# A change to a kernel

A Trainium2 kernel in raw Bass. Each change is traced through the code before it is run; then its result is given, and at the end why.

## The inputs

The reference program's inputs, by name, type and shape:

~~~text
x: float32 [3125, 256]
src: int32 [100000]
dst: int32 [100000]
L0_gnn_w_in: float32 [256, 256]
L0_gnn_b_in: float32 [256]
L0_gnn_ln1_g: float32 [2, 256]
L0_gnn_ln1_b: float32 [2, 256]
L0_gnn_ln2_g: float32 [2, 256]
L0_gnn_ln2_b: float32 [2, 256]
L0_gnn_wq: float32 [2, 256, 256]
L0_gnn_bq: float32 [2, 256]
L0_gnn_wk: float32 [2, 256, 256]
L0_gnn_bk: float32 [2, 256]
L0_gnn_wv: float32 [2, 256, 256]
L0_gnn_bv: float32 [2, 256]
L0_gnn_wo: float32 [2, 256, 256]
L0_gnn_bo: float32 [2, 256]
L0_gnn_w1: float32 [2, 256, 1024]
L0_gnn_b1: float32 [2, 1024]
L0_gnn_w2: float32 [2, 1024, 256]
L0_gnn_b2: float32 [2, 256]
L0_ffn_Wr: float32 [256, 8]
L0_ffn_br: float32 [8]
L0_ffn_W1: float32 [8, 256, 512]
L0_ffn_b1: float32 [8, 512]
L0_ffn_W2: float32 [8, 512, 256]
L0_ffn_b2: float32 [8, 256]
L0_ffn_gamma: float32 [256]
L0_ffn_beta: float32 [256]
~~~

## The kernel

This version passes the check below. Parts that the changes do not touch are left out, as marked.

~~~python
from contextlib import ExitStack
import concourse.bass as bass
from concourse import mybir
ALU = mybir.AluOpType
ACT = mybir.ActivationFunctionType
AX = mybir.AxisListType
F32 = mybir.dt.float32
BF16 = mybir.dt.bfloat16
I32 = mybir.dt.int32
U32 = mybir.dt.uint32
N, D, E = 3125, 256, 100000
H, DH = 8, 32
LAYERS, FFN = 2, 1024
NEXP, FE, TOPK = 8, 512, 2
# ... lines 15 to 17 left out
TN = 125
NT = N // TN
BT = 5
NBATCH = NT // BT
BLK = 512
NBLK = -(-E // BLK)
CH = BLK // P
VG = 4
NG = -(-(NBLK + NT - 1) // VG)
NG += -(NG - 2) % 3
NV = NG * VG
GC = VG * CH
NC = NV * CH
HV = NV // 2
LB = NBLK // 2
BIG = 1e30
ROW = 2 * D
WOFF = D - 2 * H
WCOL = D + 2 * H
QC = D + H
# ... lines 38 to 42 left out
def hold(eng, sem, value, passed):
    eng.wait_ge(sem, value)
    eng.sem_inc(passed, 1)
class Steps:
    def __init__(self, sem, base=0):
        self.sem, self.base, self.n = sem, base, 0
    def did(self, ins):
        ins.then_inc(self.sem, 1)
        self.n += 1
        return self.n
    def sync(self, eng, n=None):
        eng.wait_ge(self.sem, self.base + (self.n if n is None else n))
PASSES = {
    "in": ["norm", "turn", "proj", "norm", "turn", "qkv"],
    "mid": ["agg", "turn", "proj", "norm", "turn", "mlp", "norm", "turn", "qkv"],
    "last": ["agg", "turn", "proj", "norm", "turn", "mlp", "norm"],
    "moe": ["take", "turn", "mlp", "norm"],
}
def count(kind, *names):
    return sum(s in names for s in PASSES[kind])
PREP_IND = 16
# ... lines 64 to 70 stand in the diff
        def sb(name, shape, dt=F32):
            return ctx.enter_context(nc.sbuf_tensor(name, shape, dt))
        def sem(name):
            return ctx.enter_context(nc.semaphore(name))
        def scratch(name, shape, dt=F32):
            return nc.dram_tensor(name, shape, dt, kind="Internal").ap()
        src_rows = scratch("src_rows", [NBLK + 1, BLK], I32)
        dst_rows = scratch("dst_rows", [NBLK + 1, BLK], I32)
        key_line = scratch("key_line", [1, NC * P + 2])
        dl_line = scratch("dl_line", [1, NC * P], BF16)
        pen_f = scratch("pen_f", [1, NC * P + P], BF16)
        pen_b = scratch("pen_b", [1, NC * P], BF16)
        kv_table = scratch("kv_table", [N, ROW])
        kv_table2 = scratch("kv_table2", [N, ROW])
        h_dram = scratch("h_dram", [N, D])
        ring = sb("ring", [P, RING])
        acc = sb("acc", [TN, NT * WCOL])
        qs = sb("qs", [TN, NT * 3 * QC], BF16)
# ... lines 89 to 126 left out
        small = sb("small", [P, 64])
        stat = sb("stat", [TN, BT, 6])
        mv = sb("mv", [TN, BT, 2])
        rs = sb("rs", [TN, BT])
        exp_ix = sb("exp_ix", [1, 2], I32)
        o = 0
        def part(n, p=P):
            nonlocal o
            v = ring[0:p, o:o + n]
            o += n
            return v
        up_T = part(FFN // P * BT * TN).rearrange("p (f n) -> p f n", f=FFN // P)
        kv_b = part(BT * ROW, TN).rearrange("p (j c) -> p j c", j=BT)
        tok = part(BT * D, TN).rearrange("p (j c) -> p j c", j=BT)
        tok_T = part(2 * BT * TN).rearrange("p (a n) -> p a n", a=2)
        qf = part(BT * QC, TN).rearrange("p (j c) -> p j c", j=BT)
# ... lines 143 to 148 stand in the diff
        w_down = part(FFN // P * D).rearrange("p (f n) -> p f n", f=FFN // P)
        row_qkv, row_sq, row_down = part(3 * D, 1), part(D, 1), part(D, 1)
        assert o <= RING
        o = 0
        e_i = part(2 * 2 * BLK, HV).rearrange("p (a m e) -> p a m e", a=2, m=2)
        e_src = part(2 * BLK, HV).rearrange("p (m e) -> p m e", m=2)
        e_dst = part(2 * BLK, HV).rearrange("p (m e) -> p m e", m=2)
        e_val = part(2 * BLK, HV).rearrange("p (m e) -> p m e", m=2)
        e_key = part(2 * BLK, HV).rearrange("p (m e) -> p m e", m=2)
        e_dl = part(2 * BLK, HV).rearrange("p (m e) -> p m e", m=2)
        e_prev = part(2 * BLK, HV).rearrange("p (m e) -> p m e", m=2)
        e_next = part(2 * BLK, HV).rearrange("p (m e) -> p m e", m=2)
# ... lines 161 to 171 left out
        bank = [ctx.enter_context(nc.psum_tensor(f"bank{i}", [P, 512], F32)) for i in range(8)]
        b_q, b_ss, b_acc, b_ch, b_p, b_hot = bank[0:2], bank[2], bank[3:5], bank[5], bank[6], bank[7]
        hot_T = b_hot[:, 0:CH * P // 2].bitcast(BF16).rearrange("p (c e) -> p c e", c=CH)
        chunk = ring[:, :].rearrange("p (g c w) -> p g c w", g=SLOTS, c=GC)
        acc_t = acc[:, :].rearrange("p (t w) -> p t w", t=NT)
        iota_v = part(NV)
        ind = part(2 * NV, LB).rearrange("p (a v) -> p a v", a=2)
        assert o <= RING
        S = {n: sem(n) for n in (
            "sp_passed", "pool_passed", "dve_passed", "pool_const", "pads", "edges_in", "edges_copied", "last_in", "prep", "prep_pe", "blocks", "keys", "penalties",
            "prep_done", "edges_over", "rows_in", "lines_out", "lines_in", "turned_rows",
            "w_in_dma", "w_pe", "w_dve", "w_step", "kv_out", "h_out", "out_done", "pass_over",
            "tab0", "tab1", "tab2", "hot_turned", "hot_copied", "onehot", "q_ready", "q_used", "score", "ss_ready", "ss_copied",
            "ch_dve", "ch_pe", "ch_act", "ix_staged", "w_ready", "d_ready", "agg", "agg_used", "edge_step", "route",
# ... lines 186 to 192 stand in the diff
        PASS_NO = {"in": 0, "mid": 1, "last": 2, "moe": 3}
        b2_rows = x_in[0:1, 0:TOPK, :]
        MLP_CUT = ((0, 3 * TN), (3 * TN, 2 * TN))
        def tiles_of(engine, visit, n):
            _, t = nc.values_load_multi_w_load_instructions(
                t_row[0:1, bass.ds(visit, n)], engines=[engine], min_val=0, max_val=NT - 1,
                skip_runtime_bounds_check_because="t_row is a count cut off at NT - 1")
            return t
        def in_slots(eng, group):
            for k in range(SLOTS):
                group(k, k, True)
# ... lines 204 to 218 left out
        vec, ten, sca, gps, syn = nc.vector, nc.tensor, nc.scalar, nc.gpsimd, nc.sync
        @block.sync
        def _(sp):
            sp.dma_start(o_load.bitcast(I32), A["src"].rearrange("(p c) -> p c", p=TN)).then_inc(S["edges_in"], 16)
            sp.dma_start(o_load2.bitcast(I32), A["dst"].rearrange("(p c) -> p c", p=TN)).then_inc(S["edges_in"], 16)
# ... lines 224 to 227 left out
            sp.dma_start(li[LB - 1:LB, 1:2], A["dst"].rearrange("(a e) -> a e", a=1)[:, E - 1:E]).then_inc(S["last_in"], 16)
# ... lines 229 to 239 left out
            sp.dma_start(key_line[:, 0:1], small[0:1, 10:11]).then_inc(S["lines_out"], 16)
            sp.dma_start(key_line[:, NC * P + 1:NC * P + 2], small[0:1, 10:11]).then_inc(S["lines_out"], 16)
# ... lines 242 to 257 left out
            def load_w(kind, layer):
# ... lines 259 to 262 left out
                else:
                    todo += [(w_sq[:, :, :], A["L0_gnn_wo"][layer].rearrange("(a p) n -> p a n", p=P)),
# ... lines 265 to 268 left out
                             (row_down[:, :], A["L0_gnn_b2"][layer:layer + 1, :]),
                             (g_col[:, 2, :], A["L0_gnn_ln2_g"][layer].rearrange("(a p) -> p a", p=P)),
                             (g_col[:, 3, :], A["L0_gnn_ln2_b"][layer].rearrange("(a p) -> p a", p=P))]
                if kind in ("in", "mid"):
                    nl = 0 if kind == "in" else layer + 1
                    for i, n in enumerate("qkv"):
                        todo += [(w_qkv[:, :, i * D:(i + 1) * D], A[f"L0_gnn_w{n}"][nl].rearrange("(a p) n -> p a n", p=P)),
                                 (row_qkv[:, i * D:(i + 1) * D], A[f"L0_gnn_b{n}"][nl:nl + 1, :])]
                    todo += [(g_col[:, 0, :], A["L0_gnn_ln1_g"][nl].rearrange("(a p) -> p a", p=P)),
                             (g_col[:, 1, :], A["L0_gnn_ln1_b"][nl].rearrange("(a p) -> p a", p=P))]
                for o_, i_ in todo:
# ... lines 280 to 294 stand in the diff
                            sp.dma_start(kv_out.rearrange("(t p) c -> p t c", p=TN)[:, bass.ds(it * BT + j, 1), :],
# ... lines 296 to 308 stand in the diff
                        hold(sp, S["agg"], k * VG + (layer * NV - (SLOTS - 1) * VG), S["sp_passed"])
                    t = S[f"tab{slot}"]
                    for hh in range(H):
                        for d, line in ((0, pen_f), (1, pen_b)):
                            sp.dma_start(pens[hh * GC:(hh + 1) * GC, slot, d, :],
                                         line[:, bass.ds(k * (GC * P), GC * P)].rearrange("a (c e) -> (a c) e", e=P)).then_inc(t, 16)
                    sp.dma_start(dt[:, slot, :], dl_line[:, bass.ds(k * (GC * P), GC * P)].to_broadcast([TN, GC * P])).then_inc(t, 16)
                in_slots(sp, group)
            sp.wait_ge(S["prep_done"], 1)
            load_w("in", 0)
            kv_in = kv_out = kv_table
# ... lines 320 to 324 left out
            kv_out = kv_table2
            dense("mid")
            kv_in = kv_table2
# ... lines 328 to 334 left out
            sp.dma_start(w_qkv[:, 0, 0:2 * NEXP].rearrange("p (a n) -> p a n", a=2), A["L0_ffn_Wr"].rearrange("(a p) n -> p a n", p=P)).then_inc(r, 16)
            sp.dma_start(row_qkv[:, 0:NEXP], A["L0_ffn_br"].rearrange("(a n) -> a n", a=1)).then_inc(r, 16)
            sp.dma_start(row_qkv[:, D:2 * D], A["L0_ffn_gamma"].rearrange("(a n) -> a n", a=1)).then_inc(r, 16)
            sp.dma_start(row_qkv[:, 2 * D:3 * D], A["L0_ffn_beta"].rearrange("(a n) -> a n", a=1)).then_inc(r, 16)
            sp.wait_ge(S["chosen"], 1)
            f = FE // P
            for i in range(TOPK):
                ex = sp.value_load(exp_ix[0:1, i:i + 1], min_val=0, max_val=NEXP - 1)
                sp.dma_start(w_up[:, :, i * FE:(i + 1) * FE], A["L0_ffn_W1"].rearrange("x (a p) n -> p (x a) n", p=P)[:, bass.ds(ex * 2, 2), :]).then_inc(r, 16)
                sp.dma_start(up_bias[:, i * f:(i + 1) * f], A["L0_ffn_b1"].rearrange("x (f p) -> p (x f)", p=P)[:, bass.ds(ex * f, f)]).then_inc(r, 16)
                sp.dma_start(w_down[:, i * f:(i + 1) * f, :], A["L0_ffn_W2"].rearrange("x (f p) n -> p (x f) n", p=P)[:, bass.ds(ex * f, f), :]).then_inc(r, 16)
                sp.dma_start(b2_rows[:, i, :], A["L0_ffn_b2"][bass.ds(ex, 1), :]).then_inc(r, 16)
            dense("moe")
        @block.gpsimd
        def _(pool):
            c = S["pool_const"]
            gps.iota(iota_f[:, :], pattern=[[1, P]], base=0, channel_multiplier=0, allow_small_or_imprecise_dtypes=True).then_inc(c, 1)
            gps.iota(iota_p[:, :], pattern=[[0, 1]], base=0, channel_multiplier=1, allow_small_or_imprecise_dtypes=True).then_inc(c, 1)
            gps.iota(iota_v, pattern=[[1, NV]], base=0, channel_multiplier=0, allow_small_or_imprecise_dtypes=True).then_inc(c, 1)
# ... lines 354 to 359 left out
            for a, rows in enumerate((src_rows, dst_rows)):
                for m in range(2):
                    gps.indirect_dma_start(out=e_i[:, a, m, :].bitcast(I32), out_offset=None, in_=rows,
                                           in_offset=bass.IndirectOffsetOnAxis(ap=small[0:HV, 12 + m:13 + m].bitcast(U32), axis=0)).then_inc(S["rows_in"], 16)
            def dense(kind):
                s, n_norm = PS[kind], count(kind, "norm")
                with pool.Fori(0, NBATCH) as it:
                    for k in range(n_norm):
                        hold(pool, s["stat"], it * (n_norm * BT) + (k + 1) * BT, S["pool_passed"])
                        gps.tensor_scalar(rs[:, :], mv[:, :, 1], EPS, 1.0, ALU.add, ALU.mult).then_inc(s["rs_step"], 1)
                        hold(pool, s["rs_step"], it * n_norm + k + 1, S["pool_passed"])
                        gps.tensor_tensor(rs[:, :], rs[:, :], half[0:TN, :], ALU.pow).then_inc(s["rs_ready"], 1)
            def gathers(layer):
                def group(k, slot, first):
                    if not first:
                        hold(pool, S["agg"], k * VG + (layer * NV - (SLOTS - 1) * VG - VG + 1), S["pool_passed"])
                    gps.tensor_copy(stage_ix[:, slot, :], src_ix[:, bass.ds(k * GC, GC)]).then_inc(S["ix_staged"], 1)
                    hold(pool, S["ix_staged"], k + (layer * NG + 1), S["pool_passed"])
                    for cc in range(GC):
                        if cc and cc % CH == 0 and not first:
                            hold(pool, S["agg"], k * VG + (layer * NV - SLOTS * VG + cc // CH + 1), S["pool_passed"])
                        gps.indirect_dma_start(out=chunk[:, slot, cc, :], out_offset=None, in_=table,
                                               in_offset=bass.IndirectOffsetOnAxis(ap=stage_ix[:, slot, cc:cc + 1], axis=0)).then_inc(gath[slot][cc // CH], 16)
                in_slots(pool, group)
            dense("in")
            pool.wait_ge(S["kv_out"], NT * 16)
            pool.wait_ge(S["pass_over"], 1)
            pool.wait_ge(S["h_out"], NBATCH * 16)
# ... lines 388 to 390 left out
            pool.wait_ge(S["kv_out"], 2 * NT * 16)
            pool.wait_ge(S["pass_over"], 2)
            pool.wait_ge(S["h_out"], 2 * NBATCH * 16)
# ... lines 394 to 398 left out
        def _(pe):
# ... lines 400 to 402 left out
            for m in range(2):
                for j in range(2):
                    mm = ten.matmul(bank[1][0:HV, m:m + 1], ind[:, j, m * HV:(m + 1) * HV], ones[0:LB, 0:1], start=(j == 0), stop=(j == 1))
            mm.then_inc(S["prep_pe"], 1)
            pe.wait_ge(S["pool_const"], 5)
            pe.wait_ge(S["penalties"], 1)
            for a, t in enumerate((e_src, e_next)):
                for m in range(2):
                    for j in range(CH):
                        mm = ten.transpose(bank[2 + 2 * a + m][:, j * HV:(j + 1) * HV], t[:, m, j * P:(j + 1) * P], ident[0:HV, 0:HV])
            mm.then_inc(S["turned_rows"], 1)
            ten.transpose(bank[0][0:H, 256:256 + P], lane_h[:, :], ident[:, :]).then_inc(S["turned_rows"], 1)
            def fold(kind):
                pe.wait_ge(S["w_in_dma"], 16 * W_TOTAL[kind])
                mm = None
                if kind in ("in", "mid"):
                    for c0, c1, b in ((0, 512, bank[4]), (512, 768, bank[5])):
                        for a in range(2):
                            mm = ten.matmul(b[0:1, 0:c1 - c0], g_col[:, 1, a:a + 1], w_qkv[:, a, c0:c1], start=(a == 0), stop=(a == 1))
                if kind in ("mid", "last"):
                    for f in range(FFN // P):
                        for a in range(2):
                            mm = ten.matmul(bank[6][:, f:f + 1], w_up[:, a, f * P:(f + 1) * P], g_col[:, 3, a:a + 1], start=(a == 0), stop=(a == 1))
                mm.then_inc(S["w_pe"], 1)
            def dense(kind):
                s = PS[kind]
                n_turn, n_mm = count(kind, "turn") * BT, count(kind, "proj", "mlp", "qkv") * BT
                n_used = count(kind, "proj", "mlp") * BT
                n_mlp = FFN // P * 2
                with pe.Fori(0, NBATCH) as it:
                    turn = used = kvc = 0
                    for stage in PASSES[kind]:
                        if stage == "turn":
                            for j in range(BT):
                                pe.wait_ge(s["tok"], it * n_turn + turn + j + 1)
                                if j >= 2:
                                    pe.wait_ge(s["evac"], it * n_turn + turn + j - 1)
                                for a in range(2):
                                    mm = ten.transpose(bank[j % 2][:, a * TN:(a + 1) * TN], tok[:, j, a * P:(a + 1) * P], ident[0:TN, 0:TN])
                                mm.then_inc(s["turned"], 1)
                            turn += BT
                        elif stage == "proj":
                            for j in range(BT):
                                pe.wait_ge(s["evac"], it * n_turn + turn - BT + j + 1)
                                if j >= 3:
                                    pe.wait_ge(s["used"], it * n_used + used + j - 2)
                                o_ = bank[4 + j % 3][0:TN, 0:D]
                                ten.matmul(o_, ones[0:1, 0:TN], row_sq[:, :], start=True, stop=False)
                                for a in range(2):
                                    mm = ten.matmul(o_, tok_T[:, a, j * TN:(j + 1) * TN], w_sq[:, a, :], start=False, stop=(a == 1))
                                mm.then_inc(s["mm"], 1)
                            used += BT
                        elif stage == "mlp":
                            pe.wait_ge(s["evac"], it * n_turn + turn)
                            for n in range(n_mlp):
                                f, (c0, cn) = n // 2, MLP_CUT[n % 2]
                                if n >= 4:
                                    pe.wait_ge(s["gelu"], it * n_mlp + n - 3)
                                for a in range(2):
                                    mm = ten.matmul(bank[n % 4][:, 0:cn], w_up[:, a, f * P:(f + 1) * P], tok_T[:, a, c0:c0 + cn], start=(a == 0), stop=(a == 1))
                                mm.then_inc(s["up"], 1)
                            pe.wait_ge(s["gelu"], it * n_mlp + n_mlp)
                            for j in range(BT):
                                if j >= 3:
                                    pe.wait_ge(s["used"], it * n_used + used + j - 2)
                                o_ = bank[4 + j % 3][0:TN, 0:D]
                                ten.matmul(o_, ones[0:1, 0:TN], row_down[:, :], start=True, stop=False)
                                for f in range(FFN // P):
                                    mm = ten.matmul(o_, up_T[:, f, j * TN:(j + 1) * TN], w_down[:, f, :], start=False, stop=(f == FFN // P - 1))
                                mm.then_inc(s["mm"], 1)
                            used += BT
                        elif stage == "qkv":
                            for j in range(BT):
                                pe.wait_ge(s["evac"], it * n_turn + turn - BT + j + 1)
                                if j >= 2:
                                    pe.wait_ge(s["kvc"], it * BT + j - 1)
                                for c0, c1, b in ((0, 512, bank[4 + 2 * (j % 2)]), (512, 768, bank[5 + 2 * (j % 2)])):
                                    ten.matmul(b[0:TN, 0:c1 - c0], ones[0:1, 0:TN], row_qkv[:, c0:c1], start=True, stop=False)
                                    for a in range(2):
                                        mm = ten.matmul(b[0:TN, 0:c1 - c0], tok_T[:, a, j * TN:(j + 1) * TN], w_qkv[:, a, c0:c1], start=False, stop=(a == 1))
                                mm.then_inc(s["mm"], 1)
            def edges(layer):
                def queries(k, slot, t, pairs, first=False):
# ... lines 486 to 490 left out
                    for b in pairs:
                        if not (first and b < 2):
                            pe.wait_ge(S["q_used"], gk * (GC // 2) + b - 1)
                        for cc in (2 * b, 2 * b + 1):
                            hot = dt[:, slot, cc * P:(cc + 1) * P]
                            for p3 in range(3):
                                mm = ten.matmul(b_q[b % 2][:, cc % 2 * D:(cc % 2 + 1) * D], hot, qs[:, bass.ds(t[b // 2] * (3 * QC) + p3 * QC, D)], start=(p3 == 0), stop=(p3 == 2))
                            for p3 in range(3):
                                mm = ten.matmul(b_ss[:, cc * H:(cc + 1) * H], hot, qs[:, bass.ds(t[b // 2] * (3 * QC) + (p3 * QC + D), H)], start=(p3 == 0), stop=(p3 == 2))
                        mm.then_inc(S["q_ready"], 1)
                def turn_hot(k, slot, v, first):
                    if not (first and v == 0):
                        pe.wait_ge(S["hot_copied"], k * VG + (layer * NV + v))
                    for c4 in range(CH):
                        cc = v * CH + c4
                        mm = ten.transpose(hot_T[:, c4, 0:TN], dt[:, slot, cc * P:(cc + 1) * P], ident_b[0:TN, 0:TN])
                    mm.then_inc(S["hot_turned"], 1)
                def maxima(k, n):
                    pe.wait_ge(S["ch_dve"], (k + layer * NG) * CH_DVE + {1: C_SP, 2: C_ENDS, 3: C_XY}[n])
                    if n == 1:
                        mm = ten.transpose(b_ch[:, 0:P], sp_e[:, :, :].rearrange("p h c -> p (h c)"), ident[:, :])
                    elif n == 2:
                        mm = ten.matmul(b_ch[0:H, 128:160], lane_h[:, :], ends[:, :, :].rearrange("p a c -> p (a c)"), start=True, stop=True)
                    else:
                        mm = ten.matmul(b_ch[:, 160:192], lane_hT[:, :], flows, start=True, stop=True)
                    mm.then_inc(S["ch_pe"], 1)
                def step(k, slot, turn, first, left):
# ... lines 518 to 525 left out
                    def sums(v):
# ... lines 527 to 530 left out
                        for c4 in range(CH):
                            cc = v * CH + c4
                            mm = ten.matmul(b_acc[v % 2][0:TN, 0:WCOL], dhot[:, cc, :], chunk[:, slot, cc, WOFF:ROW], start=(c4 == 0), stop=(c4 == CH - 1))
# ... lines 534 to 582 left out
            for a in range(2):
                for t in range(NT):
                    mm = ten.matmul(bank[0][:, a:a + 1], acc_t[:, t, a * P:(a + 1) * P], ones[0:TN, 0:1], start=(t == 0), stop=(t == NT - 1))
            mm.then_inc(S["route_pe"], 1)
            pe.wait_ge(S["route_dma"], 64)
            pe.wait_ge(S["route"], R_MEAN)
            for a in range(2):
                mm = ten.matmul(bank[1][0:1, 0:NEXP], small[:, a:a + 1], w_qkv[:, 0, a * NEXP:(a + 1) * NEXP], start=(a == 0), stop=(a == 1))
            mm.then_inc(S["route_pe"], 1)
            ten.matmul(bank[7][0:TN, :], ones[0:1, 0:TN], row_qkv[:, D:3 * D], start=True, stop=True).then_inc(S["route_pe"], 1)
            pe.wait_ge(S["route"], R_TOPW)
            ten.matmul(bank[2][:, 0:TOPK], ones[0:1, :], small[0:1, 62:64], start=True, stop=True).then_inc(S["route_pe"], 1)
# ... lines 595 to 597 left out
        def _(act):
            def dense(kind):
                s = PS[kind]
                n_turn, n_mm = count(kind, "turn") * BT, count(kind, "proj", "mlp", "qkv") * BT
                n_mlp = FFN // P * 2
                with act.Fori(0, NBATCH) as it:
                    turn = mm = 0
                    for stage in PASSES[kind]:
                        if stage == "turn":
                            for j in range(BT):
                                act.wait_ge(s["turned"], it * n_turn + turn + j + 1)
                                sca.activation(tok_T[:, :, j * TN:(j + 1) * TN], bank[j % 2][:, 0:2 * TN].rearrange("p (a n) -> p a n", a=2), ACT.Copy).then_inc(s["evac"], 1)
                            turn += BT
                        elif stage == "mlp":
                            for n in range(n_mlp):
                                f, (c0, cn) = n // 2, MLP_CUT[n % 2]
# ... lines 614 to 619 stand in the diff
                                sca.activation(qf[:, j, 0:D], b0[0:TN, 0:D], ACT.Copy)
# ... lines 621 to 630 stand in the diff
                def copy_self(k, slot):
                    act.wait_ge(S["q_ready"], (k + layer * NG) * (GC // 2) + GC // 2)
                    sca.activation(ss_e[:, slot, :, :].rearrange("p h c -> p c h"), b_ss[:, 0:P].rearrange("p (c h) -> p c h", h=H), ACT.Copy).then_inc(S["ss_copied"], 1)
                def step(k, slot, turn, first, left):
                    gk = k + layer * NG
                    def copy_hot(v):
                        act.wait_ge(S["hot_turned"], gk * VG + v + 1)
                        sca.activation(dhot[:, v * CH:(v + 1) * CH, :], hot_T[:, :, 0:TN], ACT.Copy).then_inc(S["hot_copied"], 1)
                    c = S["ch_act"]
                    act.wait_ge(S["ch_dve"], gk * CH_DVE + C_DM)
                    sca.activation(m_new[:, 2:3], m_new[:, 1:2], ACT.Exp).then_inc(c, 1)
                    copy_hot(0)
# ... lines 643 to 647 left out
                    sca.activation(b_p[:, 0:P].rearrange("p (c h) -> p c h", h=H), a0, ACT.Exp).then_inc(c, 1)
                    sca.activation(chunk[:, slot, :, WOFF:WOFF + H], a0, ACT.Exp).then_inc(c, 1)
                    sca.activation(own_e[:, :], arg[:, 1, :], ACT.Exp).then_inc(c, 1)
# ... lines 651 to 661 left out
            for n, (at, i_, w, b_) in enumerate(((R_E1, 8, NEXP, 58), (R_E2, 16, NEXP, 58), (R_E3, 60, TOPK, 58))):
                act.wait_ge(S["route"], at)
                sca.activation(small[0:1, i_:i_ + w], small[0:1, i_:i_ + w], ACT.Exp, bias=small[0:1, b_:b_ + 1]).then_inc(S["route_act"], 1)
            dense("moe")
        @block.vector
        def _(v):
# ... lines 668 to 670 left out
            vec.memset(small[0:1, 10:11], -2.0).then_inc(S["pads"], 1)
# ... lines 672 to 740 left out
            v.sem_inc(S["prep_done"], 1)
            def fold(kind):
# ... lines 743 to 753 left out
                    ws.sync(v)
                    ws.did(ts(row_qkv[:, 0:D], row_qkv[:, 0:D], sc, None, ALU.mult))
                if kind in ("mid", "last"):
                    ws.did(tt(up_bias[:, :], up_bias[:, :], bank[6][:, 0:FFN // P], ALU.add))
                    for a in range(2):
                        ws.did(ts(w_up[:, a, :], w_up[:, a, :], g_col[:, 2, a:a + 1], None, ALU.mult))
                ws.sync(v)
                assert ws.n == W_STEPS[kind], ws.n
                v.sem_inc(S["w_dve"], 1)
            def dense(kind):
                s = PS[kind]
# ... lines 765 to 856 stand in the diff
                es.did(vec.memset(acc[:, :], 0.0))
                es.did(vec.memset(g_run[:, GC:GC + 1], -BIG))
                es.sync(v)
                def onehot(k, slot, turn):
                    v.wait_ge(S[f"tab{slot}"], turn * (17 * 16) + (layer * USES[slot] + 1) * 17 * 16)
                    ts(dt[:, slot, :], dt[:, slot, :], iota_p[0:TN, :], None, ALU.is_equal).then_inc(S["onehot"], 1)
                def scores(k, slot, turn, b):
                    gk = k + layer * NG
                    if b % 2 == 0:
                        v.wait_ge(gath[slot][b // 2], turn * (CH * 16) + (layer * USES[slot] + 1) * CH * 16)
                    v.wait_ge(S["q_ready"], gk * (GC // 2) + b + 1)
                    pair = chunk[:, slot, 2 * b:2 * b + 2, 0:D]
                    tt(pair, pair, b_q[b % 2][:, :].rearrange("p (c w) -> p c w", c=2), ALU.mult).then_inc(S["q_used"], 1)
                    if b % 2:
                        v.wait_ge(S["q_used"], gk * (GC // 2) + b + 1)
                        c0 = 2 * b - 2
                        vec.tensor_reduce(s_e[:, slot, :, c0:c0 + CH].rearrange("p h c -> p c h"),
                                          chunk[:, slot, c0:c0 + CH, 0:D].rearrange("p c (h d) -> p c h d", h=H), AX.X, ALU.add).then_inc(S["score"], 1)
# ... lines 875 to 891 left out
                def over_chunks(k, st):
                    st.sync(v)
                    pe(k, 2)
                    c0 = k * GC
# ... lines 896 to 903 left out
                def step(k, slot, turn, first, left):
# ... lines 905 to 908 left out
                    head = Steps(S["ch_dve"], (gk + 1) * CH_DVE)
# ... lines 910 to 916 left out
                    def weigh(q):
                        val = chunk[:, slot, q * CH:(q + 1) * CH, D:ROW].rearrange("p c (d h) -> p c d h", h=H)
# ... lines 919 to 985 left out
                head = Steps(S["ch_dve"], layer * NG * CH_DVE)
# ... lines 987 to 1067 left out
~~~

## The check

Each version is built for the chip and then run in the instruction-level simulator with its race detector on. The run must end, and the outputs must be finite and agree with the reference within bounds. A version can fail by a data race, a semaphore race, a deadlock, NaN or inf, wrong values, a read of memory that it has not written, or a refusal by the build. The simulator fills memory that was never written with NaN and refuses most reads of bytes that still belong to an earlier tile. The race detector takes semaphore waits and drains, with what follows from them, as order. Queue order serves between TensorE's matmuls and transposes, except in the row-tile case below; on another engine it does not order a compute instruction's write after an earlier compute instruction's read, whatever the distance. It also counts as data races, when nothing orders them, two engines on one PSUM bank and 32-partition quadrant, reads included; two matmuls from different row tiles of one tiling mode into one bank and quadrant; and two Pool instructions in which different Q7 cores both read or both write the same 16 partitions, the cores being counted from each operand's start partition. A wait on an engine's compute instruction covers its earlier compute instructions. Most reads of SBUF or PSUM bytes last written under another tensor's name are refused, padding included.

## Change 1, to the kernel above

~~~diff
--- before.py
+++ after.py
@@ -64,7 +64,8 @@
 C_SP, C_ENDS, C_XY, C_DM, C_MU, C_ARG, C_SELF = 1, 5, 8, 10, 18, 21, 23
 R_MEAN, R_E1, R_E2, R_E3, R_TOPW, R_WEIGHTS = 1, 4, 17, 38, 41, 46
 W_STEPS = {"in": 7, "mid": 10, "last": 3}
-D_STEPS = {"in": 21, "mid": 26, "last": 21, "moe": 25}
+H_STEPS = {"in": 5, "mid": 5, "last": 5, "moe": 0}
+D_STEPS = {"in": 19, "mid": 24, "last": 16, "moe": 21}
 def program(nc, A, out):
     ctx = ExitStack()
     with ctx, nc.allow_non_contiguous_dma(reason="index tables and columns of vectors, once"):
@@ -143,6 +144,9 @@
         qr = part(BT * QC, TN).rearrange("p (j c) -> p j c", j=BT)
         x_in = part(BT * D, TN).rearrange("p (j c) -> p j c", j=BT)
         h_b = part(BT * D, TN).rearrange("p (j c) -> p j c", j=BT)
+        own_v = part(BT * D, TN).rearrange("p (j c) -> p j c", j=BT)
+        h_spare = kv_b.rearrange("p j c -> p (j c)")[:, 0:BT * D].rearrange("p (j c) -> p j c", j=BT)
+        h_n = {"mid": x_in, "last": h_spare, "moe": h_spare}
         w_qkv = part(2 * 3 * D).rearrange("p (a n) -> p a n", a=2)
         w_sq = part(2 * D).rearrange("p (a n) -> p a n", a=2)
         w_up = part(2 * FFN).rearrange("p (a n) -> p a n", a=2)
@@ -186,7 +190,7 @@
             "route_dma", "route_pe", "route_act", "chosen")}
         gath = [[sem(f"gath{g}{q}") for q in range(VG)] for g in range(SLOTS)]
         PS = {k: {n: sem(f"{n}_{k}") for n in (
-            "x_in", "stat", "rs_ready", "rs_step", "dve", "tok", "turned", "evac", "mm", "used", "up", "gelu", "qf", "kvc", "cast", "rest", "done")}
+            "x_in", "x_late", "out_free", "head", "stat", "rs_ready", "rs_step", "dve", "tok", "turned", "evac", "mm", "used", "up", "gelu", "kvc", "done")}
             for k in PASSES}
         CH_DVE, CH_PE, CH_ACT = 23, 5, 4
         W_TOTAL = {"in": 10, "mid": 26, "last": 34}
@@ -280,15 +284,28 @@
                     sp.dma_start(o_, i_).then_inc(S["w_in_dma"], 16)
             def dense(kind):
                 s, no = PS[kind], PASS_NO[kind]
-                with sp.Fori(0, NBATCH) as it:
-                    def rows(t, c0=0, c1=None):
-                        return t.rearrange("(t p) c -> p t c", p=TN)[:, bass.ds(it * BT, BT), c0:c1]
-                    if kind in ("in", "last"):
-                        sp.dma_start(x_in[:, :, :], rows(A["x"])).then_inc(s["x_in"], 16)
-                    if kind != "in":
-                        sp.dma_start(h_b[:, :, :], rows(h_dram)).then_inc(s["x_in"], 16)
-                    if kind in ("mid", "last"):
-                        sp.dma_start(kv_b[:, :, D:ROW], rows(kv_in, D, ROW)).then_inc(s["x_in"], 16)
+                n_tok, n_used = count(kind, "turn") * BT, count(kind, "proj", "mlp") * BT
+                def rows(t, it, c0=0, c1=None):
+                    return t.rearrange("(t p) c -> p t c", p=TN)[:, bass.ds(it * BT, BT), c0:c1]
+                def load_x(it):
+                    sp.dma_start(x_in[:, :, :], rows(A["x"], it)).then_inc(s["x_late" if kind == "last" else "x_in"], 16)
+                def load_h(it):
+                    sp.dma_start(h_n[kind][:, :, :], rows(h_dram, it)).then_inc(s["x_in"], 16)
+                def load_v(it):
+                    sp.dma_start(own_v[:, :, :], rows(kv_in, it, D, ROW)).then_inc(s["x_in"], 16)
+                def batch(it, last):
+                    if not last:
+                        if kind == "in":
+                            hold(sp, s["tok"], it * n_tok + BT, S["sp_passed"])
+                            load_x(it + 1)
+                        if kind in ("mid", "last"):
+                            hold(sp, s["tok"], it * n_tok + BT, S["sp_passed"])
+                            load_v(it + 1)
+                            hold(sp, s["used"], it * n_used + BT, S["sp_passed"])
+                            load_h(it + 1)
+                        if kind == "last":
+                            hold(sp, s["stat"], it * (2 * BT) + 2 * BT, S["sp_passed"])
+                            load_x(it + 1)
                     if kind in ("in", "mid"):
                         for j in range(BT):
                             hold(sp, s["kvc"], it * BT + j + 1, S["sp_passed"])
@@ -296,13 +313,25 @@
                                          kv_b[:, j:j + 1, :]).then_inc(S["kv_out"], 16)
                     hold(sp, s["done"], it + 1, S["sp_passed"])
                     if kind == "moe":
-                        sp.dma_start(rows(out), h_b[:, :, :]).then_inc(S["out_done"], 16)
-                        hold(sp, S["out_done"], it * 16 + 16, S["sp_passed"])
+                        sp.dma_start(rows(out, it), h_b[:, :, :]).then_inc(S["out_done"], 16)
+                        if not last:
+                            load_h(it + 1)
+                        hold(sp, S["out_done"], it * 16 + 16, s["out_free"])
                     else:
-                        sp.dma_start(rows(h_dram), h_b[:, :, :]).then_inc(S["h_out"], 16)
-                        hold(sp, S["h_out"], it * 16 + (no * NBATCH + 1) * 16, S["sp_passed"])
-                    if kind in ("in", "mid"):
-                        hold(sp, S["kv_out"], it * (BT * 16) + (no * NBATCH + 1) * BT * 16, S["sp_passed"])
+                        sp.dma_start(rows(h_dram, it), h_b[:, :, :]).then_inc(S["h_out"], 16)
+                        if kind in ("in", "mid"):
+                            hold(sp, S["kv_out"], it * (BT * 16) + (no * NBATCH + 1) * BT * 16, S["sp_passed"])
+                        hold(sp, S["h_out"], it * 16 + (no * NBATCH + 1) * 16, s["out_free"])
+                sp.sem_inc(s["out_free"], 1)
+                if kind in ("mid", "last"):
+                    load_v(0)
+                if kind != "in":
+                    load_h(0)
+                if kind in ("in", "last"):
+                    load_x(0)
+                with sp.Fori(0, NBATCH - 1) as it:
+                    batch(it, False)
+                batch(NBATCH - 1, True)
             def tables(layer):
                 def group(k, slot, first):
                     if not first:
@@ -614,6 +643,7 @@
                                 act.wait_ge(s["up"], it * n_mlp + n + 1)
                                 sca.activation(up_T[:, f, c0:c0 + cn], bank[n % 4][:, 0:cn], ACT.Gelu, bias=up_bias[:, f:f + 1]).then_inc(s["gelu"], 1)
                         elif stage == "qkv":
+                            act.wait_ge(s["out_free"], it + 1)
                             for j in range(BT):
                                 act.wait_ge(s["mm"], it * n_mm + mm + j + 1)
                                 b0, b1 = bank[4 + 2 * (j % 2)], bank[5 + 2 * (j % 2)]
@@ -621,10 +651,6 @@
                                 sca.activation(kv_b[:, j, 0:D], b0[0:TN, D:2 * D], ACT.Copy)
                                 sca.activation(kv_b[:, j, D:ROW].rearrange("p (d h) -> p h d", h=H),
                                                b1[0:TN, 0:D].rearrange("p (h d) -> p h d", h=H), ACT.Copy).then_inc(s["kvc"], 1)
-                            for r, src in ((0, qf), (1, qr)):
-                                act.wait_ge(s["qf"], it * 2 + r + 1)
-                                dst = qs[:, bass.ds(it * (BT * 3 * QC) , BT * 3 * QC)].rearrange("p (j r c) -> p j r c", j=BT, r=3)[:, :, r, :]
-                                sca.activation(dst, src, ACT.Copy).then_inc(s["cast"], 1)
                         if stage in ("proj", "mlp"):
                             mm += BT
             def edges(layer):
@@ -765,92 +791,117 @@
                 n_tok, n_mm = count(kind, "turn") * BT, count(kind, "proj", "mlp", "qkv") * BT
                 n_used = count(kind, "proj", "mlp") * BT
                 n_norm = count(kind, "norm")
-                n_x = {"in": 16, "mid": 32, "last": 48, "moe": 16}[kind]
-                with v.Fori(0, NBATCH) as it:
+                n_x = {"in": 16, "mid": 32, "last": 32, "moe": 16}[kind]
+                def tiles_of_batch(it):
+                    return acc[:, bass.ds(it * (BT * WCOL), BT * WCOL)].rearrange("p (j w) -> p j w", j=BT)
+                def norm(it, no, src, dst, ready, st):
+                    for j in range(BT):
+                        st.did(vec.bn_stats(stat[:, j, :], src[:, j, :]))
+                    hold(v, st.sem, st.base + st.n, S["dve_passed"])
+                    for j in range(BT):
+                        vec.bn_aggr(mv[:, j, :], stat[:, j, :]).then_inc(s["stat"], 1)
+                    v.wait_ge(s["stat"], it * (n_norm * BT) + (no + 1) * BT)
+                    v.wait_ge(s["rs_ready"], it * n_norm + no + 1)
+                    for j in range(BT):
+                        ins = ts(dst[:, j, 0:D], src[:, j, :], mv[:, j, 0:1], rs[:, j:j + 1], ALU.subtract, ALU.mult)
+                        if ready is None:
+                            st.did(ins)
+                        else:
+                            ins.then_inc(ready, 1)
+                def head(it):
+                    st = Steps(s["head"], it * H_STEPS[kind])
+                    if kind != "moe":
+                        v.wait_ge(s["x_in"], it * n_x + n_x)
+                    tiles = tiles_of_batch(it)
+                    if kind == "in":
+                        norm(it, 0, x_in, tok, s["tok"], st)
+                    elif kind == "moe":
+                        for j in range(BT):
+                            vec.tensor_copy(tok[:, j, :], tiles[:, j, 0:D]).then_inc(s["tok"], 1)
+                    else:
+                        z, own = tiles[:, :, 0:H], tiles[:, :, H:2 * H]
+                        val = tiles[:, :, 2 * H:WCOL].rearrange("p j (d h) -> p j d h", h=H)
+                        den = small[0:TN, 0:BT * H].rearrange("p (j h) -> p j h", h=H)
+                        mine = own_v.rearrange("p j (d h) -> p j d h", h=H)
+                        st.did(tt(den, z, own, ALU.add)); st.sync(v)
+                        st.did(ts(den, den, 1e-30, None, ALU.max)); st.sync(v)
+                        st.did(vec.reciprocal(den, den))
+                        st.did(tt(mine, mine, own.rearrange("p j (a h) -> p j a h", a=1).to_broadcast([TN, BT, DH, H]), ALU.mult)); st.sync(v)
+                        st.did(tt(mine, mine, val, ALU.add)); st.sync(v)
+                        for j in range(BT):
+                            tt(tok[:, j, :].rearrange("p (h d) -> p d h", h=H), own_v[:, j, :].rearrange("p (d h) -> p d h", h=H),
+                               den[:, j:j + 1, :].to_broadcast([TN, DH, H]), ALU.mult).then_inc(s["tok"], 1)
+                    assert st.n == H_STEPS[kind], (kind, st.n)
+                def batch(it, last):
                     st = Steps(s["dve"], it * D_STEPS[kind])
-                    mm = used = norm = tokn = 0
-                    v.wait_ge(s["x_in"], it * n_x + n_x)
-                    tiles = acc[:, bass.ds(it * (BT * WCOL), BT * WCOL)].rearrange("p (j w) -> p j w", j=BT)
-                    for k, stage in enumerate(PASSES[kind]):
-                        if stage == "agg":
-                            z, own = tiles[:, :, 0:H], tiles[:, :, H:2 * H]
-                            val = tiles[:, :, 2 * H:WCOL].rearrange("p j (d h) -> p j d h", h=H)
-                            den = small[0:TN, 0:BT * H].rearrange("p (j h) -> p j h", h=H)
-                            st.did(tt(den, z, own, ALU.add)); st.sync(v)
-                            st.did(ts(den, den, 1e-30, None, ALU.max)); st.sync(v)
-                            st.did(vec.reciprocal(den, den)); st.sync(v)
-                            mine = kv_b[:, :, D:ROW].rearrange("p j (d h) -> p j d h", h=H)
-                            def over_d(x):
-                                return x.rearrange("p j (a h) -> p j a h", a=1).to_broadcast([TN, BT, DH, H])
-                            st.did(tt(mine, mine, over_d(own), ALU.mult)); st.sync(v)
-                            st.did(tt(mine, mine, val, ALU.add)); st.sync(v)
-                            for j in range(BT):
-                                tt(tok[:, j, :].rearrange("p (h d) -> p d h", h=H), kv_b[:, j, D:ROW].rearrange("p (d h) -> p d h", h=H),
-                                   den[:, j:j + 1, :].to_broadcast([TN, DH, H]), ALU.mult).then_inc(s["tok"], 1)
-                            tokn += BT
-                        elif stage == "take":
-                            for j in range(BT):
-                                vec.tensor_copy(tok[:, j, :], tiles[:, j, 0:D]).then_inc(s["tok"], 1)
-                            tokn += BT
-                        elif stage in ("proj", "mlp"):
+                    mm = used = 0
+                    norms, turns = int(kind == "in"), 1
+                    tiles = tiles_of_batch(it)
+                    stages = PASSES[kind][1:]
+                    def next_head():
+                        if not last:
+                            v.wait_ge(s["evac"], it * n_tok + n_tok)
+                            head(it + 1)
+                    v.wait_ge(s["out_free"], it + 1)
+                    if kind == "moe":
+                        next_head()
+                    for k, stage in enumerate(stages):
+                        if stage in ("proj", "mlp"):
                             for j in range(BT):
                                 v.wait_ge(s["mm"], it * n_mm + mm + j + 1)
                                 r = bank[4 + j % 3][0:TN, 0:D]
                                 if kind == "in":
-                                    vec.tensor_copy(h_b[:, j, :], r).then_inc(s["used"], 1)
+                                    ins = vec.tensor_copy(h_b[:, j, :], r)
                                 elif kind == "moe":
-                                    tt(tok[:, j, :], tok[:, j, :], r, ALU.add).then_inc(s["used"], 1)
+                                    ins = tt(tiles[:, j, 0:D], tiles[:, j, 0:D], r, ALU.add)
+                                elif stage == "proj":
+                                    ins = tt(h_b[:, j, :], h_n[kind][:, j, :], r, ALU.add)
                                 else:
-                                    tt(h_b[:, j, :], h_b[:, j, :], r, ALU.add).then_inc(s["used"], 1)
+                                    ins = tt(h_b[:, j, :], h_b[:, j, :], r, ALU.add)
+                                ins.then_inc(s["used"], 1)
                             mm += BT
                             used += BT
-                            v.wait_ge(s["used"], it * n_used + used)
+                            hold(v, s["used"], it * n_used + used, S["dve_passed"])
                             if kind == "last" and stage == "mlp":
+                                v.wait_ge(s["x_late"], it * 16 + 16)
                                 st.did(tt(h_b[:, :, :], h_b[:, :, :], x_in[:, :, :], ALU.add)); st.sync(v)
                         elif stage == "norm":
-                            src = x_in[:, :, :] if kind == "in" and norm == 0 else tok if kind == "moe" else h_b[:, :, :]
-                            for j in range(BT):
-                                st.did(vec.bn_stats(stat[:, j, :], src[:, j, :]))
-                            hold(v, s["dve"], st.base + st.n, S["dve_passed"])
-                            for j in range(BT):
-                                vec.bn_aggr(mv[:, j, :], stat[:, j, :]).then_inc(s["stat"], 1)
-                            norm += 1
-                            v.wait_ge(s["stat"], it * (n_norm * BT) + norm * BT)
-                            v.wait_ge(s["rs_ready"], it * n_norm + norm)
-                            feeds = k + 1 < len(PASSES[kind])
-                            for j in range(BT):
-                                dst = tok[:, j, :] if kind != "last" or feeds else tiles[:, j, 0:D]
-                                ins = ts(dst, src[:, j, :], mv[:, j, 0:1], rs[:, j:j + 1], ALU.subtract, ALU.mult)
-                                if feeds:
-                                    ins.then_inc(s["tok"], 1)
-                                else:
-                                    st.did(ins)
+                            feeds = k + 1 < len(stages)
+                            src = tiles[:, :, 0:D] if kind == "moe" else h_b
+                            dst = tok if feeds else h_b if kind == "moe" else tiles
+                            norm(it, norms, src, dst, s["tok"] if feeds else None, st)
+                            norms += 1
                             if feeds:
-                                tokn += BT
+                                turns += 1
+                                if turns == n_tok // BT:
+                                    next_head()
                             else:
-                                st.sync(v)
-                            if kind == "moe":
-                                for j in range(BT):
-                                    st.did(tt(tok[:, j, :], tok[:, j, :], bank[7][0:TN, 0:D], ALU.mult)); st.sync(v)
-                                    st.did(tt(tok[:, j, :], tok[:, j, :], bank[7][0:TN, D:2 * D], ALU.add)); st.sync(v)
-                                    st.did(tt(h_b[:, j, :], h_b[:, j, :], tok[:, j, :], ALU.add))
                                 st.sync(v)
                         elif stage == "qkv":
                             for j in range(BT):
                                 v.wait_ge(s["kvc"], it * BT + j + 1)
                                 st.did(tt(qr[:, j, 0:D], qf[:, j, 0:D], kv_b[:, j, 0:D], ALU.mult)); st.sync(v)
-                                ins = vec.tensor_reduce(qf[:, j, D:QC], qr[:, j, 0:D].rearrange("p (h d) -> p h d", h=H), AX.X, ALU.add)
-                                st.did(ins)
+                                st.did(vec.tensor_reduce(qf[:, j, D:QC], qr[:, j, 0:D].rearrange("p (h d) -> p h d", h=H), AX.X, ALU.add))
                             st.sync(v)
-                            v.sem_inc(s["qf"], 1)
                             q3 = qs[:, bass.ds(it * (BT * 3 * QC), BT * 3 * QC)].rearrange("p (j r c) -> p j r c", j=BT, r=3)
-                            v.wait_ge(s["cast"], it * 2 + 1)
-                            tt(qr, qf, q3[:, :, 0, :], ALU.subtract).then_inc(s["qf"], 1)
-                            v.wait_ge(s["cast"], it * 2 + 2)
-                            st.did(tt(q3[:, :, 2, :], qr, q3[:, :, 1, :], ALU.subtract))
+                            st.did(vec.tensor_copy(q3[:, :, 0, :], qf)); st.sync(v)
+                            st.did(tt(qr, qf, q3[:, :, 0, :], ALU.subtract)); st.sync(v)
+                            st.did(vec.tensor_copy(q3[:, :, 1, :], qr)); st.sync(v)
+                            st.did(tt(q3[:, :, 2, :], qr, q3[:, :, 1, :], ALU.subtract)); st.sync(v)
+                    if kind == "moe":
+                        v.wait_ge(s["x_in"], it * n_x + n_x)
+                        gain, shift = bank[7][0:TN, 0:D], bank[7][0:TN, D:2 * D]
+                        for x, op in ((gain, ALU.mult), (shift, ALU.add)):
+                            for j in range(BT):
+                                st.did(tt(h_b[:, j, :], h_b[:, j, :], x, op))
                             st.sync(v)
+                        st.did(tt(h_b[:, :, :], h_b[:, :, :], h_n[kind][:, :, :], ALU.add)); st.sync(v)
                     assert st.n == D_STEPS[kind], (kind, st.n)
                     v.sem_inc(s["done"], 1)
+                head(0)
+                with v.Fori(0, NBATCH - 1) as it:
+                    batch(it, False)
+                batch(NBATCH - 1, True)
                 v.sem_inc(S["pass_over"], 1)
             def edges(layer):
                 es = Steps(S["edge_step"], layer * 2)
~~~

### Trace

1. The diff, in order.
- `H_STEPS` is new and `D_STEPS` changes.
- The ring gains `own_v`. `h_spare` views `kv_b`, and `h_n` picks `x_in` or `h_spare`.
- Semaphores `x_late`, `out_free`, `head` replace `qf`, `cast`, `rest`.
- SP: the loads for `it + 1` move into batch `it`, and the last batch is peeled off the loop.
- ACT: a wait on `out_free` precedes `qkv`, and the two casts into `qs` are gone.
- DVE: the first stage becomes `head(it)`, issued one batch early by `next_head()`. The casts into `q3` move here, and moe accumulates in `tiles`.
- PE: no line changes.

2. Ring space. Columns up to `h_b`: 5000 + 2560 + 1280 + 1250 + 1320 + 1320 + 1280 + 1280 = 15290. `own_v` gives 16570. The weights 1536 + 512 + 2048 + 2048 and the rows 1280 give 23994. The definitions of `SLOTS` and `RING` are left out. The `chunk` view needs SLOTS·16·512 = 8192·SLOTS, and three slots (suggested by `% 3` in `NG`) make 24576. The sum fits there.

3. Step counts.
- `head`: "in" has 5 `bn_stats`; mid and last have add, max, reciprocal, mult, add = 5; moe 0. These match `H_STEPS`.
- `dve`: "in" is 5 + 10 + 4 = 19; mid is 10 + 14 = 24; last is 5 + 1 + 10 = 16; moe is 10 + 10 + 1 = 21. All match `D_STEPS`, so the assertions hold.

4. Does `out_free` hang? SP gives 1 before the loads, and one more after each batch's stores. Batch 0 needs 1, batch 1 needs 2, batch 4 needs 5. The fifth comes from the store of batch 3. In batch `it` SP first waits for `tok` at `it * n_tok + BT`, met by `head(it)`, which DVE issued earlier. For mid and last it then waits for `used` at `it * n_used + BT`, met in `proj`, before DVE reaches `next_head()`. The loads that `head(it + 1)` awaits are therefore issued in time. No cycle appears.

5. Are loads overwriting live data? `own_v` is reloaded after five `tok` increments, which follow its last reads. In mid, `x_in` holds h and is reloaded after `used` for proj, its only reader. In last, `x_in` is reloaded after the second norm's `stat`, later than the add of x. In moe, `h_spare` is reloaded after `done`. In last and moe no ACT `qkv` writes `kv_b`. These close.

6. The removed casts. `q3[:, :, 0, :]`, the remainder, `q3[:, :, 1, :]` and the final subtract each have `st.sync(v)` after them on DVE. `qf` is rewritten by ACT in batch `it + 1` only after `mm`, which rests on the last norm's `tok`, issued on DVE after batch `it`'s final sync. `kv_b` is further guarded by `out_free`. The `qf` and `cast` waits are replaced by these.

7. `tok` and banks 0 and 1. `next_head()` waits for `evac` at `it * n_tok + n_tok`, so all transposes that read the old `tok` are done and their banks read. For in, batch 0: evac 10, then `tok` 11 to 15, which PE awaits as `1 * 10 + 0 + j + 1`. In the norms, the hold on `bn_stats` covers earlier reads of `mv` on DVE. This closes.

8. Banks 4 to 6 across a batch boundary. PE writes `bank[4 + j % 3]` and waits for `used` only `if j >= 3`. For j = 0, 1, 2 something else must order PE behind DVE's reads of the previous group. Before the change, the next batch's first `tok` came after all DVE work of the batch. Now the question is which `used` reads precede the early `tok`.
- "in": `next_head()` follows proj and its `hold(v, s["used"], ...)`. The only later users of banks 4 to 7 are the qkv matmuls, read by ACT. PE's proj in `it + 1` waits for `evac`, an ACT instruction issued after those reads, which covers them. Closed.
- mid: `next_head()` comes at turns = 3, after the mlp `used` hold. The same ACT argument closes it.

9. last, batch 0. `n_tok` is 10 and `turns` reaches 2 at the first norm, so `next_head()` runs before DVE's mlp stage. `tok` 11 to 15 are therefore given before DVE reads any mlp result. PE then runs mlp of batch 0: down j = 3 writes bank 4 after `used` 6, j = 4 writes bank 5 after `used` 7. Nothing makes PE wait for `used` 8, 9 or 10, the reads of bank 6 (j = 2), bank 4 (j = 3) and bank 5 (j = 4).
 - PE goes on to batch 1: `tok` 11 is already met, the transposes go to banks 0 and 1, ACT evacuates them, and `proj` with j = 0 waits for `evac` 11 and writes bank 4.
 - DVE's read `tt(h_b[:, j, :], h_b[:, j, :], r, ALU.add)` for j = 3 of batch 0 reads bank 4, on the same partitions 0 to 124 and columns 0 to 255.
 - Could `evac` carry the order? ACT's work between waits only for `up` and `turned`, both from PE, so of DVE's mlp reads after the early `tok` only the two that PE itself waited for (`used` 6 and 7) enter that chain. Could SP? PE's dense loop waits for no SP semaphore. The first `used` wait in batch 1 is at j = 3, too late.
 The accesses are unordered. The Trainium skill's PSUM page adds that a TensorE write and a VectorE read on one bank and quadrant at once is a collision that the hardware does not stall.

10. moe repeats it: `next_head()` runs at the start of the batch, before any DVE mlp read. PE of batch 1 can pass turn and up-projection and write bank 4 at j = 0 with no wait for `used` 4 of batch 0. `gelu` comes from ACT and again does not depend on DVE's reads.

11. Weighing. Counts, loads, the `qs` casts and the in and mid passes hold together. The early `tok` in last frees PE to overwrite bank 4 beside DVE's read of it, with no ordering on any schedule. A detector based on waits should report it whatever the timing, first in last. Wrong values would be only a possible consequence. The forecast is a data race.

Verdict before the run: it fails with a data race (chance of passing: 4 in 100).

### Result

The version failed with a data race.

~~~text
PsumBankConflict: PSUM bank conflict (core 0): PE WRITE(bank4) and the earlier DVE READ(bank4) both use PSUM bank 4, partitions 0-31, and nothing orders them: the earlier instruction is DVE instruction #5624 and engine PE is only synchronized with DVE instructions through #5622.
Prior Instruction I-12696 : DVE TensorTensor wait:S[mm_last]>=R[DVE_tmp_12693] out=[dt.float32@ring_set+14778:[[24576, 125], [1, 256]]] in=[dt.float32@ring_set+14778:[[24576, 125], [1, 256]], dt.float32@bank4_set:[[512, 125], [1, 256]]] op=AluOpType.add  update:S[used_last]++1
Current Instruction I-8061 :  PE Matmult wait:S[evac_last]>=R[PE_tmp_8032] out=[dt.float32@bank4_set:[[512, 125], [1, 256]]] in=[dt.float32@ring_set+23482:[[24576, 1], [1, 256]], dt.float32@ones_set:[[128, 1], [1, 125]]] start_tensor_calc=True stop_tensor_calc=False tile_size=(32, 128) tile_position=(0, 0) 
~~~

## Trying a fix

Step 9 found it. The DVE read is the mlp add into `h_b` (`used_last`). The PE write is the first `proj` matmul, whose stationary operand is `ones` and which waits only for `evac_last`. Instruction #5624 lies past the synchronized #5622. Step 10 names the same slip in moe.

~~~diff
--- before.py
+++ after.py
@@ -472,4 +472,5 @@
                             turn += BT
                         elif stage == "proj":
+                            pe.wait_ge(s["used"], it * n_used + used)
                             for j in range(BT):
                                 pe.wait_ge(s["evac"], it * n_turn + turn - BT + j + 1)
@@ -492,4 +493,5 @@
                                 mm.then_inc(s["up"], 1)
                             pe.wait_ge(s["gelu"], it * n_mlp + n_mlp)
+                            pe.wait_ge(s["used"], it * n_used + used)
                             for j in range(BT):
                                 if j >= 3:
~~~

Each group on banks 4 to 6 now starts after every `used` of earlier groups: 10 for last's second batch, 5 for moe's. Those DVE reads need only earlier matmuls, so no cycle forms, and the first wait is for 0. The early `tok` stays. No step count or space total changes. The remaining risk is a fault in last or moe that the stop hid; their loads, `tiles` and `h_b` appear ordered. Chance of passing: 86 in 100.

The patched version passed the check.

The run confirms that the check accepts the patch with both waits together; neither was run alone, nor was the patched version run on a chip. It cures the race, and adds slightly more order than needed: j = 0 also awaits the j = 4 read on another bank, giving up that overlap. The early `tok` stays. The forecast's "need only earlier matmuls" is false: in last those reads also follow `next_head()`, which awaits `x_in` and `evac`. Neither of these needs a later matmul, so there is still no cycle.

## Why change 1 failed

The rule comes from the check: two engines on one PSUM bank and quadrant need an order, reads included. Before the change, the next batch's first `tok` followed all DVE work of the old batch, so PE's unguarded writes for j = 0, 1 and 2 came after every earlier read. A chip is at risk: the Trainium skill's PSUM page says such overlap raises an error and can corrupt the read.

The trace in hindsight. The forecast was right, and by the right cause. Step 9 decided it and holds. The three slots of step 2 were a guess past left-out lines; the row stride of 24576 in the message bears it out. Step 4 states SP's wait for `tok` too widely: SP has no such wait in moe, nor in the peeled last batch; its conclusion is not affected. Step 10's moe hazard was not reported, since the run stopped in `last`, but the recount supports it: the last mlp wait is for `used` 2, while bank 4 is last read at `used` 4. The patched version closes it with the wait before the down-projection. There the mid pass gains nothing, because its `evac` wait already follows the `proj` reads.

To carry over. When a software pipeline releases the next batch's first input early, recheck every buffer or PSUM bank whose first few writes carry no wait of their own and relied on the previous batch having finished.
